# A change to a kernel

A Trainium2 kernel in raw Bass. Each change is traced through the code before it is run; then its result is given, and at the end why.

## The inputs

The reference program's inputs, by name, type and shape:

~~~text
x: float32 [16, 64, 256]
ctx_1024: float32 [16, 256, 256]
L0_xattn_Wq: float32 [256, 256]
L0_xattn_Wk: float32 [256, 256]
L0_xattn_Wv: float32 [256, 256]
L0_xattn_Wo: float32 [256, 256]
L0_xattn_pre_g: float32 [256]
L0_xattn_pre_b: float32 [256]
L0_xattn_ln_g: float32 [256]
L0_xattn_ln_b: float32 [256]
L0_attn_W_qkv: float32 [256, 768]
L0_attn_b_qkv: float32 [768]
L0_attn_W_out: float32 [256, 256]
L0_attn_b_out: float32 [256]
L0_ffn_Wg: float32 [256, 8]
L0_ffn_W1: float32 [8, 256, 1024]
L0_ffn_b1: float32 [8, 1024]
L0_ffn_W2: float32 [8, 1024, 256]
L0_ffn_b2: float32 [8, 256]
~~~

## The kernel

This version passes the check below. Parts that the changes do not touch are left out, as marked.

~~~python
import numpy as np
import concourse.bass as bass
from concourse import mybir
from contextlib import ExitStack
FP32 = mybir.dt.float32
ALU = mybir.AluOpType
ACT = mybir.ActivationFunctionType
AX = mybir.AxisListType
P = 128
B, SQ, D = 16, 64, 256
SK = 256
PAIRS = B // 2
DK = D // P
XH, XD = 8, 32
EPS = 1e-5
CLIP = 10000.0
XSCALE = 1.0 / 16.0
E, FF, CAP = 8, 1024, 256
NT = PAIRS
# ... lines 20 to 32 left out
def build(nc, t, h_dram, out):
    ctx = ExitStack()
    with ctx:
        def sb(name, shape, dt=FP32):
            return ctx.enter_context(nc.sbuf_tensor(name, shape, dt))
        def sem(name):
            return ctx.enter_context(nc.semaphore(name))
        def at_least(engine, s, value, start=0):
            if not isinstance(value, int) or value > 0:
                engine.wait_ge(s, value + start)
        def alone(engine):
            engine.sem_inc(passed, 1)
        bank = [ctx.enter_context(nc.psum_tensor(f"bank{i}", [P, 512], FP32)) for i in range(8)]
        wq, wk, wv, wo = (sb(n, [P, DK, D]) for n in ("wq", "wk", "wv", "wo"))
        preg, preb = sb("preg", [P, DK]), sb("preb", [P, DK])
        lng, lnb = sb("lng", [P, D]), sb("lnb", [P, D])
        ident = sb("ident", [P, P])
# ... lines 50 to 52 left out
        wo_out = sb("wo_out", [P, PAIRS, D])
# ... lines 54 to 58 left out
        ctxN = [shared[:, 2 + u, :].rearrange("p (k n) -> p k n", k=4) for u in range(2)]
# ... lines 60 to 66 left out
        zq = sb("zq", [P, D])
        zqT = sb("zqT", [P, DK, P])
# ... lines 69 to 71 left out
        mx, tmx, nmx = sb("mx", [P, XH]), sb("tmx", [P, XH]), sb("nmx", [P, XH])
        nlo, elo = sb("nlo", [P, XH]), sb("elo", [P, XH])
        prob = sb("prob", [P, XH, SK])
        probT = sb("probT", [P, XH, 2, P])
# ... lines 76 to 79 left out
        zo, ong, on = sb("zo", [P, D]), sb("ong", [P, D]), sb("on", [P, D])
        onT = sb("onT", [P, DK, P])
# ... lines 82 to 144 left out
        S = [bank[0], bank[1]]
        R = [bank[2], bank[3]]
        PT = [bank[4], bank[5]]
        O = bank[6][:, 0:XH * (XD + 1)].rearrange("p (h e) -> p h e", h=XH)
        wv_in, w_in, x_in = sem("wv_in"), sem("w_in"), sem("x_in")
        ctxT_in = [sem(f"ctxT_in{u}") for u in range(2)]
        ctxN_in = [sem(f"ctxN_in{u}") for u in range(2)]
        const_set = sem("const_set")
        bdq_zero = sem("bdq_zero")
        x_mv_set, x_rr_set = sem("x_mv_set"), sem("x_rr_set")
        max_step, stat_step, o_step, x_step, p_step = (sem(n) for n in ("max_step", "stat_step", "o_step", "x_step", "p_step"))
        cstat_set, z_set, zq_set = sem("cstat_set"), sem("z_set"), sem("zq_set")
        v_mm, zT_mm, zqT_mm, k_mm, q_mm = sem("v_mm"), sem("zT_mm"), sem("zqT_mm"), sem("k_mm"), sem("q_mm")
        v_set, zT_set, zqT_set, k_set, q_set = sem("v_set"), sem("zT_set"), sem("zqT_set"), sem("k_set"), sem("q_set")
        s_mm, nmx_set, nlo_set, exp_set, elo_set, guard_set = (sem(n) for n in ("s_mm", "nmx_set", "nlo_set", "exp_set", "elo_set", "guard_set"))
        pT_mm, pT_setv, pT_seta, pv_mm, o_set, ostat_set = (sem(n) for n in ("pT_mm", "pT_setv", "pT_seta", "pv_mm", "o_set", "ostat_set"))
        ro_set, zo_set, on_set, xb_set = sem("ro_set"), sem("zo_set"), sem("on_set"), sem("xb_set")
        onT_mm, onT_set, wo_mm, wo_set = sem("onT_mm"), sem("onT_set"), sem("wo_mm"), sem("wo_set")
# ... lines 163 to 166 left out
        gelu_set = sem("gelu_set")
# ... lines 168 to 186 left out
        gate_col_set, info_step, zero_set = sem("gate_col_set"), sem("info_step"), sem("zero_set")
        up_mm, hid_set, down_mm, y_step = (sem(n) for n in ("up_mm", "hid_set", "down_mm", "y_step"))
        AO = bank[6][:, 0:AH * (AD + 1)].rearrange("p (h e) -> p h e", h=AH)
# ... lines 190 to 203 stand in the diff
                sp.sem_inc(s, 16)
            def load_pair(m, u):
                if isinstance(m, int):
                    src_T = t["ctxT"][:, m * 512:(m + 1) * 512]
                    src_N = t["ctx"][m * 512:(m + 1) * 512, :]
# ... lines 209 to 220 stand in the diff
            for w, n in ((wk, "wk"), (wq, "wq"), (wo, "wo")):
                sp.dma_start(w[:, :, :], t[n].rearrange("(c p) n -> p c n", p=P)).then_inc(w_in, 16)
            for w, n in ((preg, "preg"), (preb, "preb")):
                sp.dma_start(w[:, :], t[n]).then_inc(w_in, 16)
            for w, n in ((lng, "lng"), (lnb, "lnb")):
                sp.dma_start(w[:, :], t[n].rearrange("(a n) -> a n", a=1).to_broadcast([P, D])).then_inc(w_in, 16)
            load_pair(1, 1)
            with sp.Fori(0, 3) as i:
                load_pair(2 * i + 2, 0)
                load_pair(2 * i + 3, 1)
            sp.dma_start(sw[:, :, :, :], t["sw"].rearrange("w (c p) n -> p w c n", p=P)).then_inc(sw_in, 16)
            sp.dma_start(swo[:, :, :], t["swo"].rearrange("(c p) n -> p c n", p=P)).then_inc(sw_in, 16)
            sp.dma_start(wg[:, :, :], t["wg"].rearrange("(c p) n -> p c n", p=P)).then_inc(sw_in, 16)
            sp.dma_start(bqk[:, :, :], t["bqk"]).then_inc(sw_in, 16)
            for w, n in ((bv, "bv"), (bo, "bo")):
                sp.dma_start(w[:, :], t[n].rearrange("(a n) -> a n", a=1).to_broadcast([P, D])).then_inc(sw_in, 16)
            sp.dma_start(b1[:, :, :], t["b1"]).then_inc(b1_in, 16)
            def load_expert(e, u):
                at_least(sp, y_step, 4 * (e - 1))
                alone(sp)
                sp.dma_start(w1[u][:, :, :], t["w1"][bass.ds(e, 1), :, :].rearrange("a (c p) n -> p (a c) n", p=P)).then_inc(w_ffn_in[u], 16)
                sp.dma_start(w2[u][:, :, :], t["w2"][bass.ds(e, 1), :, :].rearrange("a (c p) n -> p (a c) n", p=P)).then_inc(w_ffn_in[u], 16)
                sp.dma_start(b2[u][:, :], t["b2"][bass.ds(e, 1), :].to_broadcast([P, D])).then_inc(w_ffn_in[u], 16)
            sp.wait_ge(pv_mm, NT)
            load_expert(0, 0)
            load_expert(1, 1)
            with sp.Fori(0, NT // 2) as i:
                for u in range(2):
                    n = 2 * i + u
                    sp.wait_ge(x3_step, 4 * n + 1)
                    alone(sp)
                    sp.dma_start(out[bass.ds(n * P, P), :], x3[u][:, :]).then_inc(x3_out[u], 16)
                    sp.wait_ge(h_set, n + 1)
                    alone(sp)
                    sp.dma_start(h_dram[bass.ds(n * P, P), :], hh[u][:, :]).then_inc(h_out[u], 16)
            with sp.Fori(1, 4) as i:
                load_expert(2 * i, 0)
                load_expert(2 * i + 1, 1)
            for q in range(2):
                sp.wait_ge(y_out[q], 16 * E)
        W_ALL = 16 * 7
        @block.tensor
        def _(pe):
            pe.sem_inc(onT_mm, 1)
# ... lines 265 to 273 stand in the diff
                    for c in range(DK):
# ... lines 275 to 324 stand in the diff
                        last = mm(S[p % 2][64 * b:64 * b + 64, j * SK:(j + 1) * SK],
# ... lines 326 to 367 stand in the diff
                        pe.wait_ge(pT_setv, 2 * n + h // 4 + 1)
                    if h % 4 == 2:
                        pe.wait_ge(pT_seta, 2 * n + h // 4 + 1)
                    for k in range(2):
                        for b in range(2):
# ... lines 373 to 382 stand in the diff
                at_least(pe, amax_step, 4 * n)
                for g in range(2):
                    mm(S[g][:, :], rep_id[:, :], causal[:, :, :], start=True, stop=False)
                    for b in range(2):
                        last = mm(S[g][64 * b:64 * b + 64, :], sqT[:, g, 64 * b:64 * b + 64], bdk[:, g, b, :, :],
                                  start=False, stop=True)
                    last.then_inc(as_mm, 1)
            def z1_transpose(m):
                pe.wait_ge(z1_set, m + 1)
                at_least(pe, av_set, m)
                for c in range(DK):
                    last = tr(R[0][:, c * P:(c + 1) * P], z1[:, c * P:(c + 1) * P], ident[:, :])
# ... lines 395 to 428 left out
            def gate_logits(n):
                pe.wait_ge(hT_set, n + 1 + 1)
                for c in range(DK):
                    last = mm(X[:, 0:E], hT[:, c, :], wg[:, c, :], start=(c == 0), stop=(c == DK - 1))
                last.then_inc(lg_mm, 1)
            def attn_values(n, u, heads):
                for hp in heads:
                    if hp % 4 == 0:
                        pe.wait_ge(apT_set, 2 * n + hp // 4 + 1)
                    for b in range(2):
                        last = mm(AO[64 * b:64 * b + 64, 2 * hp:2 * hp + 2, :], aprobT[:, hp, 64 * b:64 * b + 64],
                                  vbd[u][:, b, hp, :, :], start=True, stop=True)
                return last
# ... lines 442 to 453 stand in the diff
                if post:
                    ao_transpose(n - 1)
                if proj:
                    qk_project(n + 1, post)
                    v_project(n + 1)
                if post:
                    ao_project(n - 1)
                for g in range(2):
                    pe.wait_ge(aexp_set, 2 * n + g + 1)
                    at_least(pe, apT_set, 2 * n)
                    for k in range(4):
                        last = tr(PT[g][:, k * P:(k + 1) * P], aprob[:, 8 * g + 2 * k:8 * g + 2 * k + 2, :], ident[:, :])
                    last.then_inc(apT_mm, 1)
                pe.wait_ge(av_set, n + 1)
                at_least(pe, ao_step, 2 * n)
                attn_values(n, u, range(0, 4))
                if post:
                    if proj:
                        pe.wait_ge(sqT_set, n + 2)
                        pe.wait_ge(bdk_set, n + 2)
                    h_transpose(n - 1, 1 - u)
                attn_values(n, u, range(4, 8)).then_inc(apv_mm, 1)
                if post:
                    gate_logits(n - 1)
            def attn_last():
                ao_transpose(NT - 1)
# ... lines 480 to 486 stand in the diff
            last.then_inc(row_mm, 1)
            pe.wait_ge(fconst_set, FCONST)
            for k in range(len(SHIFTS)):
                pe.wait_ge(search_step, 5 * k + 3)
                mm(X[:, 0:1], group1[:, :], enough[:, :], start=True, stop=True).then_inc(votes_mm, 1)
            pe.wait_ge(route_step, ROUTE["lead"])
            mm(X[:, 0:2 * E], ones_f[:, :], lead[:, :, :], start=True, stop=True).then_inc(lim_mm, 1)
            for marks, ready, done in ((eq_bf, "eq_bf", tie_mm), (sel_bf, "sel_bf", slot_mm)):
                pe.wait_ge(route_step, ROUTE[ready])
                mm(X[:, 0:NT * E], upto_bf[:, :], marks[:, :, :], start=True, stop=False)
# ... lines 497 to 551 left out
        def _(dve):
            dve.sem_inc(lg_set, 1)
            v = nc.vector
            def link(ins, s, value, apart=False):
                ins.then_inc(s, 1)
                dve.wait_ge(s, value)
                if apart:
                    alone(dve)
            def ctx_stats(m, u, load):
                dve.wait_ge(ctxN_in[u], 16 * load)
                at_least(dve, z_set, m)
                for k in range(4):
                    last = v.bn_stats(c_stats[:, k, :], ctxN[u][:, k, :])
                link(last, stat_step, 2 * m + 1, True)
                for k in range(4):
                    last = v.bn_aggr(c_mv[:, k, :], c_stats[:, k, :])
                link(last, stat_step, 2 * m + 2)
                v.tensor_scalar(c_negmean[:, :], c_mv[:, :, 0], -1.0, None, ALU.mult)
                v.tensor_scalar(c_veps[:, :], c_mv[:, :, 1], EPS, None, ALU.add).then_inc(cstat_set, 1)
            def query(m):
                v.tensor_scalar(zq[:, :], x[:, bass.ds(m, 1), :], x_negmean[:, bass.ds(m, 1)], x_rr[:, bass.ds(m, 1)],
                                ALU.add, ALU.mult).then_inc(zq_set, 1)
            def evac_z(m):
                for c in range(DK):
                    dve.wait_ge(zT_mm, 2 * m + c + 1)
                    v.tensor_scalar(zT[:, c, :], R[c][:, :], preg[:, c:c + 1], preb[:, c:c + 1],
# ... lines 578 to 608 stand in the diff
                link(last, x_step, 1)
                for b in range(PAIRS):
                    last = v.bn_aggr(x_mv[:, b, :], x_stats[:, b, :])
# ... lines 612 to 647 stand in the diff
                                     rsum[:, :, :].to_broadcast([P, XH, XD]), ALU.mult), o_step, 5 * n + 2)
                link(v.bn_stats(o_stats[:, :], o_n[:, :]), o_step, 5 * n + 3, True)
                link(v.bn_aggr(o_mv[:, :], o_stats[:, :]), o_step, 5 * n + 4)
                v.tensor_scalar(o_negmean[:, :], o_mv[:, 0:1], -1.0, None, ALU.mult)
                v.tensor_scalar(o_veps[:, :], o_mv[:, 1:2], EPS, None, ALU.add).then_inc(o_step, 1)
# ... lines 653 to 659 stand in the diff
                link(v.tensor_tensor(x2[:, bass.ds(m, 1), :], x_base[:, bass.ds(m, 1), :], wo_out[:, bass.ds(m, 1), :],
                                     ALU.add), a_step, 4 * m + 1, True)
                link(v.bn_stats(a_stats[:, :], x2[:, bass.ds(m, 1), :]), a_step, 4 * m + 2, True)
                link(v.bn_aggr(a_mv[:, :], a_stats[:, :]), a_step, 4 * m + 3)
                v.tensor_scalar(a_negmean[:, :], a_mv[:, 0:1], -1.0, None, ALU.mult)
                v.tensor_scalar(a_veps[:, :], a_mv[:, 1:2], EPS, None, ALU.add).then_inc(a_step, 1)
            def z_attn(m):
                dve.wait_ge(ar_set, m + 1)
                v.tensor_scalar(z1[:, :], x2[:, bass.ds(m, 1), :], a_negmean[:, :], a_rstd[:, :],
                                ALU.add, ALU.mult).then_inc(z1_set, 1)
# ... lines 670 to 695 left out
            def attn_norm(n):
                dve.wait_ge(apv_mm, n + 1)
                link(v.reciprocal(asum[:, :, :], AO[:, :, AD:AD + 1]), ao_step, 2 * n + 1)
                v.tensor_tensor(ao[:, :].rearrange("p (h e) -> p h e", h=AH), AO[:, :, 0:AD],
                                asum[:, :, :].to_broadcast([P, AH, AD]), ALU.mult).then_inc(ao_step, 1)
            def attn_residual(n, u, sent):
# ... lines 702 to 710 left out
                v.tensor_scalar(f_veps[:, :], f_mv[:, 1:2], EPS, None, ALU.add).then_inc(x3_step, 1)
            def z_ffn(n, u, sent):
                dve.wait_ge(fr_set, n + 1)
                at_least(dve, h_out[u], 16 * sent, 16)
                v.tensor_scalar(hh[u][:, :], x3[u][:, :], f_negmean[:, :], f_rstd[:, :], ALU.add, ALU.mult).then_inc(h_set, 1)
            def keep_logits(n):
                dve.wait_ge(lg_mm, n + 1)
                v.tensor_copy(logit[:, bass.ds(n, 1), :], X[:, 0:E].rearrange("p (a e) -> p a e", a=1)).then_inc(lg_set, 1)
            def attn_first():
                dve.wait_ge(sw_in, SW_ALL)
                dve.wait_ge(aconst_set, ACONST)
                residual(0)
# ... lines 723 to 729 stand in the diff
                if proj:
                    z_attn(n + 1)
                attn_max(n, 1)
                if proj:
                    block_keys(n + 1)
                    attn_evac_v(n + 1, 1 - u)
                if post:
                    attn_residual(n - 1, 1 - u, load - 2)
                    z_ffn(n - 1, 1 - u, load - 2)
                attn_norm(n)
                if post:
                    keep_logits(n - 1)
            def attn_last():
# ... lines 743 to 749 stand in the diff
                v.tensor_scalar(offs[:, k:k + 1], chan16[:, :], shift, None, ALU.logical_shift_left)
            v.tensor_scalar(offs[:, 7:8], chan16[:, :], 3, None, ALU.bitwise_and)
            link(v.memset(base[0][:, :], 0), shift_step, 2)
# ... lines 753 to 756 left out
            for k, shift in enumerate(SHIFTS):
                old, new = base[k % 2], base[(k + 1) % 2]
                link(v.tensor_tensor(thr[:, :], old[:, :], offs[:, k:k + 1], ALU.bitwise_or), search_step, 5 * k + 1)
                link(v.tensor_scalar(over[:, :], gate_row[:, :], thr[:, :].bitcast(FP32), None, ALU.is_ge, ALU.add,
# ... lines 761 to 787 left out
            v.tensor_tensor(sel_bf[:, :, :], eqok[:, :, :], gt[:, :, :], ALU.add).then_inc(route_step, 1)
# ... lines 789 to 796 left out
            def find(e, u, turn):
# ... lines 798 to 806 left out
                v.tensor_tensor(g_slot[u][:, :], g_part[:, :], found[:, :, 4], ALU.add).then_inc(found_step, 1)
# ... lines 808 to 810 left out
            def expert_out(e, u, q):
                dve.wait_ge(down_mm, 2 * e + q + 1)
                link(v.tensor_tensor(yb[:, q, :], bank[4 + q][:, 0:D], b2[u][:, :], ALU.add), y_step, 4 * e + 2 * q + 1)
                v.tensor_scalar(y[u][q][:, :], yb[:, q, :], g_slot[u][:, q:q + 1], None, ALU.mult).then_inc(y_step, 1)
# ... lines 815 to 828 left out
            with dve.Fori(0, 3) as i:
# ... lines 830 to 833 left out
        def _(act):
            for s in (wo_set, hT_set):
                act.sem_inc(s, 1)
            a = nc.scalar
            def exps(n, p):
# ... lines 839 to 845 stand in the diff
                act.wait_ge(v_mm, 2 * m + half + 1)
                at_least(act, pv_mm, m - 1)
                a.copy(v1[u][:, 2 * half:2 * half + 2, :, 0:XD],
                       R[half][:, :].rearrange("p (k h e) -> p k h e", k=2, h=XH)).then_inc(v_set, 1)
            def evac_k(m):
# ... lines 851 to 864 stand in the diff
                    evac_v(n + 1, 1 - u, 0)
                exps(n, 2)
# ... lines 867 to 889 stand in the diff
                a.copy(z1T[:, :, :], R[0][:, 0:D].rearrange("p (c n) -> p c n", c=DK)).then_inc(z1T_set, 1)
            def evac_sq(m):
                act.wait_ge(qk_mm, m + 1)
                for g in range(2):
                    last = a.activation(sqT[:, g, :], R[1][:, g * P:(g + 1) * P], ACT.Identity, bias=bqk[:, 0, g:g + 1])
                last.then_inc(sqT_set, 1)
            def attn_exp(n, g):
                act.wait_ge(amax_step, 4 * n + 2 * g + 2)
                hs = slice(8 * g, 8 * g + 8)
                a.activation(aprob[:, hs, :], aprob[:, hs, :], ACT.Exp, scale=ASCALE).then_inc(aexp_set, 1)
            def evac_aoT(n):
                act.wait_ge(aoT_mm, n + 1)
                a.copy(aoT[:, :, :], X[:, 0:D].rearrange("p (c n) -> p c n", c=DK)).then_inc(aoT_set, 1)
            def evac_hT(n):
                act.wait_ge(hT_mm, n + 1)
                a.copy(hT[:, :, :], R[1][:, 0:D].rearrange("p (c n) -> p c n", c=DK)).then_inc(hT_set, 1)
            def attn_first():
# ... lines 907 to 913 stand in the diff
                if post:
                    evac_aoT(n - 1)
                attn_exp(n, 1)
                if proj:
                    evac_sq(n + 1)
                for g in range(2):
                    act.wait_ge(apT_mm, 2 * n + g + 1)
                    a.copy(aprobT[:, 4 * g:4 * g + 4, :], PT[g][:, :].rearrange("p (k n) -> p k n", k=4)).then_inc(apT_set, 1)
                if post:
                    evac_hT(n - 1)
# ... lines 924 to 930 stand in the diff
            for k in range(2):
                a.copy(gate_row[:, k * 512:(k + 1) * 512], S[k][:, :]).then_inc(row_set, 1)
            act.wait_ge(b1_in, 16)
            with act.Fori(0, E) as e:
                for f in range(FC):
                    if f % 2 == 0:
                        act.wait_ge(up_mm, 4 * e + f // 2 + 1)
                    a.activation(hid[:, f, :], bank[f // 2][:, (f % 2) * CAP:(f % 2 + 1) * CAP], ACT.Gelu,
                                 bias=b1[:, bass.ds(e, 1), f]).then_inc(hid_set, 1)
        @block.gpsimd
        def _(pool):
# ... lines 942 to 944 left out
            def link(ins, s, value):
                ins.then_inc(s, 1)
                pool.wait_ge(s, value)
            def z_ctx(m, u):
                pool.wait_ge(cstat_set, m + 1)
                link(g.tensor_tensor(c_rstd[:, :], c_veps[:, :], minus_half[:, 0:4], ALU.pow), p_step, m + 1)
                at_least(pool, zT_mm, 2 * m - 2)
                alone(pool)
                for k in range(4):
                    last = g.tensor_scalar(zN[u][:, k, :], ctxN[u][:, k, :], c_negmean[:, k:k + 1], c_rstd[:, k:k + 1],
                                           ALU.add, ALU.mult)
                last.then_inc(z_set, 1)
            def rstd_out(n):
                pool.wait_ge(o_step, 5 * n + 5)
                g.tensor_tensor(o_rstd[:, :], o_veps[:, :], minus_half[:, 0:1], ALU.pow).then_inc(ro_set, 1)
            def norm_out(n):
                pool.wait_ge(zo_set, n + 1)
                at_least(pool, onT_mm, n, 1)
                link(g.tensor_tensor(ong[:, :], zo[:, :], lng[:, :], ALU.mult), on_step, n + 1)
                link(g.tensor_tensor(on[:, :], ong[:, :], lnb[:, :], ALU.add), on_set, n + 1)
                g.tensor_tensor(x_base[:, bass.ds(n, 1), :], x[:, bass.ds(n, 1), :],
                                on[:, :].rearrange("p (a n) -> p a n", a=1), ALU.add).then_inc(xb_set, 1)
            def xattn_first():
                g.memset(ident[:, :], 0.0).then_inc(const_set, 1)
                pool.wait_ge(const_set, 1)
# ... lines 970 to 975 stand in the diff
                link(g.tensor_tensor(x_r2[:, :], x_rr[:, :], x_mv[:, :, 1], ALU.mult), x_chain, 3)
# ... lines 977 to 988 stand in the diff
                    pool.wait_ge(aconst_set, aconst[0])
                def pick(buf, compare, base_, pattern, channel, value):
# ... lines 991 to 1015 left out
                g.iota(slot_ids[:, :], [[1, CAP]], base=0, channel_multiplier=0, allow_small_or_imprecise_dtypes=True)
                g.iota(info[:, :, :, 0], [[0, E], [0, NT]], base=0, channel_multiplier=1, allow_small_or_imprecise_dtypes=True)
# ... lines 1018 to 1041 stand in the diff
            def bias_residual(m):
                g.tensor_tensor(x2b[:, bass.ds(m, 1), :], x2[:, bass.ds(m, 1), :],
                                bo[:, :].rearrange("p (a n) -> p a n", a=1), ALU.add).then_inc(x2b_set, 1)
            def attn_first():
# ... lines 1046 to 1052 stand in the diff
                if post:
# ... lines 1054 to 1060 stand in the diff
            view = info[:, :, :, :].rearrange("p e t c -> p t e c")
            part(g.tensor_copy(view[:, :, :, 2], gate[:, :, :]), 1)
            part(g.tensor_tensor(g_rest[:, :, :], gate[:, :, :], view[:, :, :, 2], ALU.subtract), 2)
            part(g.tensor_copy(view[:, :, :, 3], g_rest[:, :, :]), 3)
            g.tensor_tensor(view[:, :, :, 4], g_rest[:, :, :], view[:, :, :, 3], ALU.subtract).then_inc(info_set, 1)
            def gather(e, u):
                pool.wait_ge(found_step, 4 * e + 2)
                at_least(pool, exT_mm, e - 1)
                alone(pool)
                for q in range(2):
                    g.indirect_dma_start(ex[u][q][:, :], None, h_dram[:, :],
                                         bass.IndirectOffsetOnAxis(ap=tok[u][q][:, :], axis=0)).then_inc(ex_in[u][q], 16)
            def scatter(e, u):
                for q in range(2):
                    at_least(pool, y_out[q], 16 * e)
                for q in range(2):
                    pool.wait_ge(y_step, 4 * e + 2 * q + 2)
                    alone(pool)
                    g.indirect_dma_start(out[:, :], bass.IndirectOffsetOnAxis(ap=tok[u][q][:, :], axis=0), y[u][q][:, :],
                                         None, compute_op=ALU.add).then_inc(y_out[q], 16)
# ... lines 1081 to 1123 left out
~~~

## The check

Each version is built for the chip and then run in the instruction-level simulator with its race detector on. The run must end, and the outputs must be finite and agree with the reference within bounds. A version can fail by a data race, a semaphore race, a deadlock, NaN or inf, wrong values, a read of memory that it has not written, or a refusal by the build. The simulator fills memory that was never written with NaN and refuses most reads of bytes that still belong to an earlier tile.

## Change 1, to the kernel above

~~~diff
--- before.py
+++ after.py
@@ -190,14 +190,13 @@
         X = bank[7]
         passed, half_set = sem("passed"), sem("half_set")
         block = ctx.enter_context(nc.Block())
-        def schedule(prologue, step, epilogue, loop):
-            prologue()
-            step(0, 0, 1, True, False)
-            with loop(0, 3) as i:
-                step(2 * i + 1, 1, i + 2, True, True)
-                step(2 * i + 2, 0, i + 2, True, True)
-            step(7, 1, 5, False, True)
-            epilogue()
+        def schedule(step, loop, rounds):
+            step(0, 0, 1, True, False, True)
+            with loop(0, rounds) as i:
+                step(2 * i + 1, 1, i + 2, True, True, True)
+                step(2 * i + 2, 0, i + 2, True, True, True)
+            for n in range(2 * rounds + 1, NT):
+                step(n, n % 2, (n + 1) // 2 + 1, n < NT - 1, True, n < NT - 2)
         @block.sync
         def _(sp):
             for s in (*x3_out, *h_out):
@@ -209,12 +208,12 @@
                 else:
                     src_T = t["ctxT"][:, bass.ds(m * 512, 512)]
                     src_N = t["ctx"][bass.ds(m * 512, 512), :]
+                at_least(sp, z_set, m - 1)
+                alone(sp)
+                sp.dma_start(ctxN[u][:, :, :], src_N.rearrange("(k p) d -> p k d", p=P)).then_inc(ctxN_in[u], 16)
                 at_least(sp, v_mm, 2 * (m - 1))
                 alone(sp)
                 sp.dma_start(ctxT[u][:, :, :], src_T.rearrange("(c p) n -> p c n", p=P)).then_inc(ctxT_in[u], 16)
-                at_least(sp, z_set, m - 1)
-                alone(sp)
-                sp.dma_start(ctxN[u][:, :, :], src_N.rearrange("(k p) d -> p k d", p=P)).then_inc(ctxN_in[u], 16)
             sp.dma_start(wv[:, :, :], t["wv"].rearrange("(c p) n -> p c n", p=P)).then_inc(wv_in, 16)
             load_pair(0, 0)
             sp.dma_start(x[:, :, :], t["x"].rearrange("(b p) d -> p b d", p=P)).then_inc(x_in, 16)
@@ -265,9 +264,6 @@
             mm, tr = nc.tensor.matmul, nc.tensor.transpose
             def keys_values(m, u, half):
                 if half == 0:
-                    at_least(pe, q_set, m)
-                else:
-                    at_least(pe, k_set, 2 * m)
                     at_least(pe, wo_set, m - 2, 1)
                 for k in range(2):
                     kt = 2 * half + k
@@ -275,50 +271,43 @@
                         last = mm(R[half][:, k * D:(k + 1) * D], ctxT[u][:, c, kt * P:(kt + 1) * P], wv[:, c, :],
                                   start=(c == 0), stop=(c == DK - 1))
                 last.then_inc(v_mm, 1)
-            def proj_rest(m, u, post):
+            def z_transpose(m, u):
                 pe.wait_ge(z_set, m + 1)
                 for c in range(DK):
                     pe.wait_ge(v_set, 2 * m + c + 1)
                     for k in range(4):
                         last = tr(R[c][:, k * P:(k + 1) * P], zN[u][:, k, c * P:(c + 1) * P], ident[:, :])
                     last.then_inc(zT_mm, 1)
-                pe.wait_ge(zT_set, 2 * m + 1)
                 pe.wait_ge(zq_set, m + 1)
                 for c in range(DK):
-                    last = tr(R[0][:, c * P:(c + 1) * P], zq[:, c * P:(c + 1) * P], ident[:, :])
+                    last = tr(X[:, c * P:(c + 1) * P], zq[:, c * P:(c + 1) * P], ident[:, :])
                 last.then_inc(zqT_mm, 1)
+            def key_project(m):
                 pe.wait_ge(zT_set, 2 * m + 2)
-                if post:
-                    out_transpose(m - 2)
                 for g in range(2):
-                    if g == 0:
-                        pe.wait_ge(zqT_set, m + 1)
-                    elif post:
-                        pe.wait_ge(onT_set, m - 1)
                     for c in range(DK):
                         last = mm(R[g][:, :], wk[:, c, g * P:(g + 1) * P], zT[:, c, :], start=(c == 0), stop=(c == DK - 1))
                     last.then_inc(k_mm, 1)
-                pe.wait_ge(k_set, 2 * m + 1)
+            def query_project(m, post):
+                pe.wait_ge(zqT_set, m + 1)
+                if post:
+                    pe.wait_ge(onT_set, m - 1)
                 for g in range(2):
                     for c in range(DK):
-                        last = mm(R[0][:, g * P:(g + 1) * P], wq[:, c, g * P:(g + 1) * P], zqT[:, c, :], start=(c == 0), stop=(c == DK - 1))
+                        last = mm(X[:, g * P:(g + 1) * P], wq[:, c, g * P:(g + 1) * P], zqT[:, c, :], start=(c == 0), stop=(c == DK - 1))
                 last.then_inc(q_mm, 1)
-                if post:
-                    pe.wait_ge(k_set, 2 * m + 2)
-                    out_project(m - 2)
             def out_transpose(n):
                 pe.wait_ge(on_set, n + 1)
-                at_least(pe, wo_set, n, 1)
                 for c in range(DK):
-                    last = tr(R[1][:, c * P:(c + 1) * P], on[:, c * P:(c + 1) * P], ident[:, :])
+                    last = tr(X[:, D + c * P:D + (c + 1) * P], on[:, c * P:(c + 1) * P], ident[:, :])
                 last.then_inc(onT_mm, 1)
-            def out_project(n):
+            def out_project(n, to):
                 pe.wait_ge(onT_set, n + 1)
                 for c in range(DK):
-                    last = mm(R[1][:, 0:D], onT[:, c, :], wo[:, c, :], start=(c == 0), stop=(c == DK - 1))
+                    last = mm(to[:, 0:D], onT[:, c, :], wo[:, c, :], start=(c == 0), stop=(c == DK - 1))
                 last.then_inc(wo_mm, 1)
             def scores(n, p):
-                at_least(pe, exp_set, 4 * n + p - 1)
+                at_least(pe, max_step, 12 * n + 3 * p - 5)
                 for j in range(2):
                     h = 2 * p + j
                     for b in range(2):
@@ -326,42 +315,15 @@
                                   bdq[:, h // 4, h % 4, 64 * b:64 * b + 64], kT[:, h // 4, b * SK:(b + 1) * SK],
                                   start=True, stop=True)
                 last.then_inc(s_mm, 1)
-            def xattn_first():
-                pe.wait_ge(wv_in, 16)
-                pe.wait_ge(const_set, 2)
-                pe.wait_ge(ctxT_in[0], 16)
-                keys_values(0, 0, 0)
-                keys_values(0, 0, 1)
-                pe.wait_ge(w_in, W_ALL)
-                proj_rest(0, 0, False)
-            def xattn_step(n, u, load, proj, post):
-                w = 1 - u
-                pe.wait_ge(k_set, 2 * n + 2)
-                pe.wait_ge(q_set, n + 1)
-                scores(n, 0)
-                scores(n, 1)
-                if proj:
-                    pe.wait_ge(ctxT_in[w], 16 * load)
-                    keys_values(n + 1, w, 0)
-                scores(n, 2)
-                if proj:
-                    keys_values(n + 1, w, 1)
-                scores(n, 3)
-                if proj:
-                    proj_rest(n + 1, w, post)
-                elif post:
-                    out_transpose(n - 1)
-                for p in range(4):
-                    pe.wait_ge(guard_set, 4 * n + p + 1)
-                    at_least(pe, (pT_setv, pT_seta)[p % 2], 2 * n + p // 2)
-                    for j in range(2):
-                        for k in range(2):
-                            last = tr(PT[p % 2][:, (2 * j + k) * P:(2 * j + k + 1) * P],
-                                      prob[:, 2 * p + j, k * P:(k + 1) * P], ident[:, :])
-                    last.then_inc(pT_mm, 1)
-                if post and not proj:
-                    out_project(n - 1)
-                pe.wait_ge(v_set, 2 * n + 2)
+            def prob_transpose(n, p):
+                pe.wait_ge(exp_set, 4 * n + p + 1)
+                at_least(pe, (pT_setv, pT_seta)[p % 2], 2 * n + p // 2)
+                for j in range(2):
+                    for k in range(2):
+                        last = tr(PT[p % 2][:, (2 * j + k) * P:(2 * j + k + 1) * P],
+                                  prob[:, 2 * p + j, k * P:(k + 1) * P], ident[:, :])
+                last.then_inc(pT_mm, 1)
+            def values(n, u):
                 at_least(pe, o_step, 5 * n - 3)
                 for h in range(XH):
                     if h % 4 == 0:
@@ -373,10 +335,52 @@
                             last = mm(O[64 * b:64 * b + 64, h, :], probT[:, h, k, 64 * b:64 * b + 64],
                                       v1[u][:, 2 * b + k, h, :], start=(k == 0), stop=(k == 1))
                 last.then_inc(pv_mm, 1)
+            def xattn_first():
+                pe.wait_ge(wv_in, 16)
+                pe.wait_ge(const_set, 2)
+                pe.wait_ge(ctxT_in[0], 16)
+                keys_values(0, 0, 0)
+                keys_values(0, 0, 1)
+                z_transpose(0, 0)
+                pe.wait_ge(w_in, W_ALL)
+                key_project(0)
+                query_project(0, False)
+            def xattn_step(n, u, load, proj, post, ahead):
+                w = 1 - u
+                pe.wait_ge(k_set, 2 * n + 2)
+                pe.wait_ge(q_set, n + 1)
+                scores(n, 0)
+                scores(n, 1)
+                if proj:
+                    pe.wait_ge(ctxT_in[w], 16 * load)
+                    keys_values(n + 1, w, 0)
+                scores(n, 2)
+                if proj:
+                    keys_values(n + 1, w, 1)
+                scores(n, 3)
+                if proj:
+                    z_transpose(n + 1, w)
+                prob_transpose(n, 0)
+                if post:
+                    out_transpose(n - 1)
+                prob_transpose(n, 1)
+                if proj:
+                    key_project(n + 1)
+                prob_transpose(n, 2)
+                prob_transpose(n, 3)
+                if proj:
+                    query_project(n + 1, post)
+                if post:
+                    if proj:
+                        pe.wait_ge(k_set, 2 * n + 3)
+                    out_project(n - 1, R[0])
+                pe.wait_ge(v_set, 2 * n + 2)
+                values(n, u)
             def xattn_last():
-                out_transpose(7)
-                out_project(7)
-            schedule(xattn_first, xattn_step, xattn_last, pe.Fori)
+                out_transpose(NT - 1)
+                out_project(NT - 1, X)
+            xattn_first()
+            schedule(xattn_step, pe.Fori, 2)
             def attn_scores(n):
                 pe.wait_ge(sqT_set, n + 1)
                 pe.wait_ge(bdk_set, n + 1)
@@ -442,12 +446,11 @@
             def attn_first():
                 pe.wait_ge(sw_in, SW_ALL)
                 pe.wait_ge(aconst_set, ACONST)
-                pe.wait_ge(wo_set, NT + 1)
-                pe.wait_ge(o_step, 5 * NT)
+                pe.wait_ge(wo_set, NT)
                 z1_transpose(0)
                 qk_project(0, False)
                 v_project(0)
-            def attn_step(n, u, load, proj, post):
+            def attn_step(n, u, load, proj, post, ahead):
                 attn_scores(n)
                 if proj:
                     z1_transpose(n + 1)
@@ -480,7 +483,10 @@
                 ao_project(NT - 1)
                 h_transpose(NT - 1, 1)
                 gate_logits(NT - 1)
-            schedule(attn_first, attn_step, attn_last, pe.Fori)
+            attn_first()
+            xattn_last()
+            schedule(attn_step, pe.Fori, 3)
+            attn_last()
             pe.wait_ge(rep_set, 1)
             for k in range(NT):
                 last = tr(S[k // 4][:, (k % 4) * P:(k % 4 + 1) * P], gate_rep[:, k, :, :], ident[:, :])
@@ -578,31 +584,34 @@
                                     ALU.mult, ALU.add).then_inc(zT_set, 1)
                 dve.wait_ge(zqT_mm, m + 1)
                 for c in range(DK):
-                    last = v.tensor_scalar(zqT[:, c, :], R[0][:, c * P:(c + 1) * P], preg[:, c:c + 1], preb[:, c:c + 1],
+                    last = v.tensor_scalar(zqT[:, c, :], X[:, c * P:(c + 1) * P], preg[:, c:c + 1], preb[:, c:c + 1],
                                            ALU.mult, ALU.add)
                 last.then_inc(zqT_set, 1)
             def evac_q(m):
                 dve.wait_ge(q_mm, m + 1)
                 for j in range(4):
                     last = v.tensor_copy(bdq[32 * j:32 * j + 32, :, j, :],
-                                         R[0][32 * j:32 * j + 32, 0:D].rearrange("p (g n) -> p g n", g=2))
+                                         X[32 * j:32 * j + 32, 0:D].rearrange("p (g n) -> p g n", g=2))
                 last.then_inc(q_set, 1)
             def row_max(n, p):
                 dve.wait_ge(s_mm, 4 * n + p + 1)
-                if p == 0:
-                    at_least(dve, elo_set, n)
                 h = slice(2 * p, 2 * p + 2)
-                link(v.reduce_max(mx[:, h], S[p % 2][:, :].rearrange("p (j k) -> p j k", j=2), AX.X),
-                     max_step, 12 * n + 3 * p + 1)
-                link(v.tensor_scalar(tmx[:, h], mx[:, h], XSCALE, CLIP, ALU.mult, ALU.min), max_step, 12 * n + 3 * p + 2)
-                v.tensor_scalar(nmx[:, h], tmx[:, h], -CLIP, -1.0, ALU.max, ALU.mult).then_inc(max_step, 1)
+                link(v.tensor_scalar(prob[:, h, :], S[p % 2][:, :].rearrange("p (j k) -> p j k", j=2),
+                                     CLIP / XSCALE, -CLIP / XSCALE, ALU.min, ALU.max), max_step, 12 * n + 3 * p + 1)
+                link(v.reduce_max(mx[:, h], prob[:, h, :], AX.X), max_step, 12 * n + 3 * p + 2)
+                v.tensor_scalar(nmx[:, h], mx[:, h], -XSCALE, None, ALU.mult).then_inc(max_step, 1)
+            def evac_probT(n, p):
+                dve.wait_ge(pT_mm, 4 * n + p + 1)
+                v.tensor_copy(probT[:, 2 * p:2 * p + 2, :, :],
+                              PT[0][:, :].rearrange("p (j k n) -> p j k n", j=2, k=2)).then_inc(pT_setv, 1)
             def evac_onT(n):
                 dve.wait_ge(onT_mm, n + 1 + 1)
-                v.tensor_copy(onT[:, :, :], R[1][:, 0:D].rearrange("p (c n) -> p c n", c=DK)).then_inc(onT_set, 1)
+                v.tensor_copy(onT[:, :, :], X[:, D:2 * D].rearrange("p (c n) -> p c n", c=DK)).then_inc(onT_set, 1)
             def z_out(n):
                 dve.wait_ge(ro_set, n + 1)
                 v.tensor_scalar(zo[:, :], o_n[:, :], o_negmean[:, :], o_rstd[:, :], ALU.add, ALU.mult).then_inc(zo_set, 1)
             def xattn_first():
+                ctx_stats(0, 0, 1)
                 dve.wait_ge(x_in, 16)
                 for b in range(PAIRS):
                     last = v.bn_stats(x_stats[:, b, :], x[:, b, :])
@@ -612,36 +621,32 @@
                 link(last, x_step, 2)
                 v.tensor_scalar(x_negmean[:, :], x_mv[:, :, 0], -1.0, None, ALU.mult)
                 v.tensor_scalar(x_v[:, :], x_mv[:, :, 1], EPS, None, ALU.add).then_inc(x_step, 1)
-                ctx_stats(0, 0, 1)
-                dve.wait_ge(w_in, W_ALL)
                 dve.wait_ge(x_rr_set, 1)
                 query(0)
+                dve.wait_ge(w_in, W_ALL)
                 evac_z(0)
                 dve.wait_ge(const_set, 4)
                 evac_q(0)
-            def xattn_step(n, u, load, proj, post):
-                if proj:
-                    ctx_stats(n + 1, 1 - u, load)
+                ctx_stats(1, 1, 1)
+            def xattn_step(n, u, load, proj, post, ahead):
                 row_max(n, 0)
+                row_max(n, 1)
                 if post:
                     z_out(n - 1)
-                row_max(n, 1)
                 if proj:
                     query(n + 1)
                 row_max(n, 2)
                 row_max(n, 3)
-                dve.wait_ge(max_step, 12 * n + 12)
-                v.tensor_scalar(nlo[:, :], nmx[:, :], -CLIP, None, ALU.add).then_inc(nlo_set, 1)
                 if proj:
                     evac_z(n + 1)
+                evac_probT(n, 0)
                 if post:
                     evac_onT(n - 1)
+                if ahead:
+                    ctx_stats(n + 2, u, load + 1 - u)
+                evac_probT(n, 2)
                 if proj:
                     evac_q(n + 1)
-                for p in (0, 2):
-                    dve.wait_ge(pT_mm, 4 * n + p + 1)
-                    v.tensor_copy(probT[:, 2 * p:2 * p + 2, :, :],
-                                  PT[0][:, :].rearrange("p (j k n) -> p j k n", j=2, k=2)).then_inc(pT_setv, 1)
                 dve.wait_ge(pv_mm, n + 1)
                 link(v.reciprocal(rsum[:, :, :], O[:, :, XD:XD + 1]), o_step, 5 * n + 1)
                 link(v.tensor_tensor(o_n[:, :].rearrange("p (h e) -> p h e", h=XH), O[:, :, 0:XD],
@@ -653,7 +658,8 @@
             def xattn_last():
                 z_out(7)
                 evac_onT(7)
-            schedule(xattn_first, xattn_step, xattn_last, dve.Fori)
+            xattn_first()
+            schedule(xattn_step, dve.Fori, 2)
             def residual(m):
                 dve.wait_ge(gelu_set, m + 1)
                 dve.wait_ge(xb_set, m + 1)
@@ -723,7 +729,7 @@
                 z_attn(0)
                 block_keys(0)
                 attn_evac_v(0, 0)
-            def attn_step(n, u, load, proj, post):
+            def attn_step(n, u, load, proj, post, ahead):
                 if proj:
                     residual(n + 1)
                 attn_max(n, 0)
@@ -743,7 +749,10 @@
                 attn_residual(NT - 1, 1, 3)
                 z_ffn(NT - 1, 1, 3)
                 keep_logits(NT - 1)
-            schedule(attn_first, attn_step, attn_last, dve.Fori)
+            attn_first()
+            xattn_last()
+            schedule(attn_step, dve.Fori, 3)
+            attn_last()
             dve.wait_ge(fconst_set, FCONST)
             link(v.tensor_scalar(chan16[:, :], chan[:, :], 15, None, ALU.bitwise_and), shift_step, 1)
             for k, shift in enumerate(SHIFTS[:-1]):
@@ -839,7 +848,7 @@
                 act.wait_ge(max_step, 12 * n + 3 * p + 3)
                 for j in range(2):
                     h = 2 * p + j
-                    last = a.activation(prob[:, h, :], S[p % 2][:, j * SK:(j + 1) * SK], ACT.Exp,
+                    last = a.activation(prob[:, h, :], prob[:, h, :], ACT.Exp,
                                         bias=nmx[:, h:h + 1], scale=XSCALE)
                 last.then_inc(exp_set, 1)
             def evac_v(m, u, half):
@@ -851,14 +860,18 @@
                 for g in range(2):
                     act.wait_ge(k_mm, 2 * m + g + 1)
                     a.copy(kT[:, g, :], R[g][:, :]).then_inc(k_set, 1)
+            def evac_probT(n, p):
+                act.wait_ge(pT_mm, 4 * n + p + 1)
+                a.copy(probT[:, 2 * p:2 * p + 2, :, :],
+                       PT[1][:, :].rearrange("p (j k n) -> p j k n", j=2, k=2)).then_inc(pT_seta, 1)
             def evac_wo(n):
                 act.wait_ge(wo_mm, n + 1)
-                a.copy(wo_out[:, bass.ds(n, 1), :], R[1][:, 0:D].rearrange("p (a n) -> p a n", a=1)).then_inc(wo_set, 1)
+                a.copy(wo_out[:, bass.ds(n, 1), :], R[0][:, 0:D].rearrange("p (a n) -> p a n", a=1)).then_inc(wo_set, 1)
             def xattn_first():
                 evac_v(0, 0, 0)
                 evac_v(0, 0, 1)
                 evac_k(0)
-            def xattn_step(n, u, load, proj, post):
+            def xattn_step(n, u, load, proj, post, ahead):
                 exps(n, 0)
                 exps(n, 1)
                 if proj:
@@ -867,23 +880,19 @@
                 if proj:
                     evac_v(n + 1, 1 - u, 1)
                 exps(n, 3)
-                act.wait_ge(nlo_set, n + 1)
-                a.activation(elo[:, :], nlo[:, :], ACT.Exp).then_inc(elo_set, 1)
+                evac_probT(n, 1)
                 if proj:
                     evac_k(n + 1)
-                if proj and post:
-                    evac_wo(n - 1)
-                for p in (1, 3):
-                    act.wait_ge(pT_mm, 4 * n + p + 1)
-                    a.copy(probT[:, 2 * p:2 * p + 2, :, :],
-                           PT[1][:, :].rearrange("p (j k n) -> p j k n", j=2, k=2)).then_inc(pT_seta, 1)
-                if post and not proj:
+                evac_probT(n, 3)
+                if post:
                     evac_wo(n - 1)
             def xattn_last():
-                evac_wo(7)
-            schedule(xattn_first, xattn_step, xattn_last, act.Fori)
-            act.wait_ge(wo_set, NT + 1)
-            for n in range(NT):
+                act.wait_ge(wo_mm, NT)
+                a.activation(wo_out[:, NT - 1, :], X[:, 0:D], ACT.Gelu).then_inc(gelu_set, 1)
+            xattn_first()
+            schedule(xattn_step, act.Fori, 2)
+            act.wait_ge(wo_set, NT)
+            for n in range(NT - 1):
                 a.activation(wo_out[:, n, :], wo_out[:, n, :], ACT.Gelu).then_inc(gelu_set, 1)
             def evac_z1T(m):
                 act.wait_ge(z1T_mm, m + 1)
@@ -907,7 +916,7 @@
                 act.wait_ge(sw_in, SW_ALL)
                 evac_z1T(0)
                 evac_sq(0)
-            def attn_step(n, u, load, proj, post):
+            def attn_step(n, u, load, proj, post, ahead):
                 attn_exp(n, 0)
                 if proj:
                     evac_z1T(n + 1)
@@ -924,7 +933,10 @@
             def attn_last():
                 evac_aoT(NT - 1)
                 evac_hT(NT - 1)
-            schedule(attn_first, attn_step, attn_last, act.Fori)
+            attn_first()
+            xattn_last()
+            schedule(attn_step, act.Fori, 3)
+            attn_last()
             act.wait_ge(lg_set, NT + 1)
             a.activation(gate[:, :, :], logit[:, :, :], ACT.Sigmoid).then_inc(gate_set, 1)
             act.wait_ge(row_mm, 1)
@@ -970,6 +982,7 @@
                 g.affine_select(out=ident[:, :], in_=ident[:, :], compare_op=ALU.not_equal, fill=1.0, base=0,
                                 pattern=[[-1, P]], channel_multiplier=1).then_inc(const_set, 1)
                 pool.wait_ge(half_set, 1)
+                z_ctx(0, 0)
                 pool.wait_ge(x_step, 3)
                 link(g.tensor_tensor(x_r[:, :], x_v[:, :], minus_half[:, :], ALU.pow), x_chain, 1)
                 link(g.tensor_tensor(x_rr[:, :], x_r[:, :], x_r[:, :], ALU.mult), x_chain, 2)
@@ -977,12 +990,12 @@
                 link(g.tensor_scalar(x_rr[:, :], x_r2[:, :], EPS, None, ALU.add), x_chain, 4)
                 link(g.tensor_tensor(x_r2[:, :], x_rr[:, :], minus_half[:, :], ALU.pow), x_chain, 5)
                 g.tensor_tensor(x_rr[:, :], x_r2[:, :], x_r[:, :], ALU.mult).then_inc(x_rr_set, 1)
-                z_ctx(0, 0)
                 g.memset(bdq[:, :, :, :], 0.0).then_inc(const_set, 1)
                 for u in range(2):
                     last = g.memset(v1[u][:, :, :, XD:XD + 1], 1.0)
                 last.then_inc(const_set, 1)
                 pool.wait_ge(w_in, W_ALL)
+                z_ctx(1, 1)
                 def fill(buf, value):
                     g.memset(buf, value).then_inc(aconst_set, 1)
                     aconst[0] += 1
@@ -1018,24 +1031,18 @@
                 g.iota(info[:, :, :, 1], [[0, E], [P, NT]], base=0, channel_multiplier=0,
                        allow_small_or_imprecise_dtypes=True).then_inc(fconst_set, 1)
                 assert aconst[0] == ACONST, aconst
-            def xattn_step(n, u, load, proj, post):
+            def xattn_step(n, u, load, proj, post, ahead):
                 if post:
                     rstd_out(n - 1)
-                if proj:
-                    z_ctx(n + 1, 1 - u)
                 if post:
                     norm_out(n - 1)
-                pool.wait_ge(elo_set, n + 1)
-                for p in range(4):
-                    pool.wait_ge(exp_set, 4 * n + p + 1)
-                    alone(pool)
-                    for h in (2 * p, 2 * p + 1):
-                        last = g.tensor_scalar(prob[:, h, :], prob[:, h, :], 1.0, elo[:, h:h + 1], ALU.min, ALU.max)
-                    last.then_inc(guard_set, 1)
+                if ahead:
+                    z_ctx(n + 2, u)
             def xattn_last():
                 rstd_out(7)
                 norm_out(7)
-            schedule(xattn_first, xattn_step, xattn_last, pool.Fori)
+            xattn_first()
+            schedule(xattn_step, pool.Fori, 2)
             def link_pow(dst, src, ready, value, done):
                 pool.wait_ge(ready, value)
                 g.tensor_tensor(dst[:, :], src[:, :], minus_half[:, 0:1], ALU.pow).then_inc(done, 1)
@@ -1046,7 +1053,7 @@
                 pool.wait_ge(sw_in, SW_ALL)
                 link_pow(a_rstd, a_veps, a_step, 4, ar_set)
                 bias_residual(0)
-            def attn_step(n, u, load, proj, post):
+            def attn_step(n, u, load, proj, post, ahead):
                 if proj:
                     link_pow(a_rstd, a_veps, a_step, 4 * n + 8, ar_set)
                     bias_residual(n + 1)
@@ -1054,7 +1061,10 @@
                     link_pow(f_rstd, f_veps, x3_step, 4 * n, fr_set)
             def attn_last():
                 link_pow(f_rstd, f_veps, x3_step, 4 * NT, fr_set)
-            schedule(attn_first, attn_step, attn_last, pool.Fori)
+            attn_first()
+            xattn_last()
+            schedule(attn_step, pool.Fori, 3)
+            attn_last()
             def part(ins, value):
                 link(ins, info_step, value)
             pool.wait_ge(gate_set, 1)
~~~

### Trace

1. The diff, in order.
   - `schedule` takes `rounds`, and steps gain `ahead`.
   - SP loads ctxN before ctxT.
   - PE moves zq, query and `on` results from R to X (bank 7). `wo` goes to R[0], or to X for the last pair. The scores wait moves to `max_step`, the guard waits go, and prob transposes interleave with projections.
   - `xattn_last` moves after `attn_first` on all engines, and the waits on `wo_set` change.
   - DVE clamps scores from S into `prob`, takes the max there, and runs `ctx_stats` two pairs ahead.
   - ACT exponentiates `prob` in place, and the last Gelu reads X.
   - Pool drops the guard and runs `z_ctx` two pairs ahead.

2. Schedule. With rounds=2 the loop covers n=1..4, and the tail runs n=5 (u=1, load 4), 6 (0, 4) and 7 (1, 5, proj False). `ahead` is true through n=5, so the last early context is 7. With rounds=3 only n=7 is in the tail, with load 5. Nothing is skipped or repeated.

3. Context pipeline. `ctx_stats(n + 2, u, load + 1 - u)` gives pair 2 load 2 at n=0, pair 3 load 2 at n=1 and pair 4 load 3 at n=2, which matches the k-th load of each half. SP reloads ctxN for m after `z_set` m-1, so pair m-2 has been normalized. `z_ctx(m)` waits for `zT_mm` 2m-2, which covers the transposes of m-2, the last readers of that zN half. Negmean and veps are rewritten only after `z_set` m. In the prologue, `ctx_stats(1,1)` needs `z_set` 1, which Pool gives before it needs `x_rr`. No cycle appears.

4. Softmax. Clamp of (n,p) makes `max_step` 12n+3p+1. Scores wait for `12 * n + 3 * p - 5`: at n=0, p=2 that is 1, the clamp of p=0; at n=1, p=0 it is 7, the clamp of (0,2); at n=7, p=1 it is 82 = 72+9+1, the clamp of (6,3). S is free each time. The bound is 160000 before scaling, 10000 after, and nmx is -max/16, so exp stays at or below 1. `prob` is rewritten after `s_mm`, which follows the earlier prob transposes in PE order; the Trainium skill says matmuls complete in program order. ACT waits for 12n+3p+3, hence after the max has read. Both new operands in SBUF are legal.

5. R banks. `keys_values(m,.,0)` waits for `wo_set` m-1, meaning m-2 outputs plus the initial one. At step n, m=n+1, so outputs 0..n-2 have left R[0]. The step's opening wait for `k_set` 2n+2 clears both banks of keys. `out_project` into R[0] waits for `k_set` 2n+3, the first key evacuation of n+1. These close.

6. Bank 7 in the steps. In step n the PE order is `z_transpose(n+1)`, `prob_transpose(n,0)`, `out_transpose(n-1)`. The first ends with `tr(X[:, c * P:(c + 1) * P], zq...` and `zqT_mm`. DVE's `evac_z(n+1)` then reads `X[:, c * P:(c + 1) * P]` and increments `zqT_set`. The third writes `X[:, D + c * P:D + (c + 1) * P]`, same bank, all quadrants, other columns. Does anything hold that write until the read is over?
   - `prob_transpose(n,0)` waits for `exp_set` 4n+1 and `pT_setv` 2n. At n=1 these are 5 and 2; the second was reached in step 0 and the first comes from ACT after row_max(1,0). DVE reaches `evac_z(2)` only after row_max(1,3).
   - `out_transpose(0)` waits for `on_set` 1, which comes from Pool after `zo_set` 1, and DVE issues `z_out(0)` before `evac_z(2)`.
   - The wait on `zqT_set` stands only in `query_project`, later in the PE queue.

   No wait carries the completion of the zqT read to the PE. The Trainium skill's PSUM page says a TensorE write and a VectorE read in one bank and quadrant collide even at disjoint columns.

7. Can timing hide it? DVE must evacuate two 512-column R tiles before the X read; the PE has four 128-column prob transposes to do between. `on` may be ready before, since Pool's work starts after row_max(n,1). The write can thus fall beside the read at n=1 through 6. The old code put zq in R[0] and `on` in R[1], different banks, so the exposure is new. The new `pe.wait_ge(onT_set, m - 1)` in `query_project` orders the opposite pair, the `on` read against a query write.

8. Other bank 7 uses. `query_project` waits for zqT and, if post, onT. The next zq transpose follows the opening `q_set` wait. In `xattn_last`, `out_project(7, X)` waits for `onT_set` 8, and ACT's Gelu waits for `wo_mm` 8. That Gelu precedes `attn_exp(0)` on ACT, and PE waits for `aexp_set` before step 1's `ao_transpose`.

9. Phase change. `wo_set` ends at 1+7=8=NT, as both waiters ask. Gelu gives seven plus one, so `residual(7)` can meet 8. `attn_first` on DVE needs PE's v_project(0), which precedes PE's `out_transpose(7)`; Pool's `norm_out(7)` follows its `bias_residual(0)`. PE's `out_transpose(7)` needs `on_set` 8, whose chain starts with `z_out(7)` after DVE's `attn_first`. No circular wait. Bank 6 is reused by AO only after `av_set`, behind DVE's last read of O.

10. Step-internal waits. DVE does evac_z, probT 0, onT, probT 2, q; PE does pT0, out_transpose, pT1, keys, pT2, pT3, query. ACT does probT 1, keys, probT 3, wo. Each wait is on an earlier item, so no deadlock. Lines left out, such as what else lies in `shared`, cannot be checked.

11. Weighing. Values, counts and progress hold. The one open place is bank 7: PE's `on` transposes against DVE's zqT read, unordered in every step with both proj and post, and first possible at n=1. It depends on bank-level checking, which the check names. The forecast is a PSUM bank conflict reported as a data race.

Verdict before the run: it fails with a data race (chance of passing: 32 in 100).

### Result

The version failed with a data race.

~~~text
PsumBankConflict: PSUM bank conflict (core 0): DVE READ(bank7) and the earlier PE WRITE(bank7) both use PSUM bank 7, partitions 0-31, and nothing orders them: the earlier instruction is PE instruction #156 and engine DVE is only synchronized with PE instructions through #150.
Prior Instruction I-472 :  PE Matmult out=[dt.float32@bank7_set+384:[[512, 128], [1, 128]]] in=[dt.float32@ident_set:[[128, 128], [1, 128]], dt.float32@on_set+128:[[256, 128], [1, 128]]] start_tensor_calc=True stop_tensor_calc=True is_transpose=True tile_size=(128, 128) tile_position=(0, 0)  update:S[onT_mm]++1
Current Instruction I-2098 : DVE TensorScalarPtr wait:S[zqT_mm]>=R[DVE_tmp_2095] out=[dt.float32@zqT_set:[[256, 128], [1, 128]]] in=[dt.float32@bank7_set:[[512, 128], [1, 128]], dt.float32@preg_set:[[2, 128], [1, 1]], dt.float32@preb_set:[[2, 128], [1, 1]]] op0=AluOpType.mult reverse0=False op1=AluOpType.add reverse1=False apply_transpose=False is_tensor_scalar_addr=False is_scalar_tensor_tensor=False is_tensor_tensor_scan=False negate_second_output=False 
~~~

## Trying a fix

Step 6 found this fault. DVE's bank 7 read at column 0, released by `zqT_mm`, is `evac_z` reading zq; PE #156, at column 384, is the second transpose in `out_transpose`. DVE is synchronized only through PE #150. The repair must hold that write until `zqT_set` counts the same step's read.

~~~diff
--- before.py
+++ after.py
@@ -363,4 +363,6 @@
                 prob_transpose(n, 0)
                 if post:
+                    if proj:
+                        pe.wait_ge(zqT_set, n + 2)
                     out_transpose(n - 1)
                 prob_transpose(n, 1)
~~~

`evac_z(n + 1)` raises `zqT_set` to n + 2 after its last X read, and its own waits are met before PE reaches the new one, so no cycle forms. Step 7 has no zq transpose and `xattn_last` follows `q_set` 8 and `onT_set` 7. The next increment follows a later PE transpose, so the count is safe. The remaining risk is a second hazard: phases now overlap, and buffers sharing memory in left-out lines could conflict. Chance of passing: 80 in 100.

The patched version passed the check.

The pass confirms that holding `out_transpose` for the same step's `zqT_set` removes the conflict and brings no deadlock, and none of the feared conflicts over shared memory showed; the patched version was not run on a chip. The patch cures the fault with the order needed. It gives up the freedom to issue the `on` transposes, and the PE work queued behind them, before DVE's zqT read ends. By the printed waits, the new wait could also stand behind `prob_transpose(n, 1)`, with `out_transpose` moved there.

## Why change 1 failed

The rule is one of bank and partitions, not of columns: a PE write into a bank must be ordered after every pending read by another engine that touches the same bank and the same 32-partition quadrant. Here both sides cover all 128 partitions. The kernel before the change kept zq in `R[0]` and `on` in `R[1]`, two banks, so these lines needed no such wait.

On a chip (not run), the Trainium skill's PSUM page says a TensorE write and a VectorE read overlapping in one bank and quadrant raise `PSUM_COLLISION` even at disjoint columns, and the reader mostly gets wrong data.

The trace in hindsight. Step 6 decided it and holds. Step 7, "Pool's work starts after row_max(n,1)", is false: `rstd_out(n - 1)` waits only for `o_step` 5n, raised at the end of step n-1, and only `norm_out` waits for `z_out`. Step 9, "whose chain starts with `z_out(7)`", is false: `z_out(7)` itself waits for `ro_set` 8 from Pool's `rstd_out(7)`, which waits for `o_step` 40; there is still no cycle. The bank 6 claim in step 9 leans on the left-out body of `attn_evac_v`. Step 11, "bank-level checking, which the check names", is false: the check names a race detector and a data race, but no PSUM banks. The patched version's pass, with only this hunk altered, leaves the softmax, context and phase-change doubts without a failure in the simulator.

To carry over. When results of two engines' chains are moved into one PSUM bank at different columns, check that each PE write is ordered after every pending read by another engine in the same bank and quadrant. The order may come from a direct wait or through other waits, but it must hold before the write; a wait later in the PE queue does not give it.
